# First version of a fused embedding, distance-attention and soft-tree expert kernel on hand-synchronised engines, four batches to a group

A Trainium2 kernel in raw Bass, reviewed for correctness before it was run.

## The reference

~~~python
import numpy as np
import jax
import jax.numpy as jnp
def _softmax(x, axis=-1):
    return jax.nn.softmax(x, axis=axis)
def _gelu(x):
    return jax.nn.gelu(x, approximate=True)
def _silu(x):
    return jax.nn.silu(x)
def _sigmoid(x):
    return jax.nn.sigmoid(x)
def _layernorm(x, axis=-1, eps=1e-05):
    m = jnp.mean(x, axis=axis, keepdims=True)
    v = jnp.var(x, axis=axis, keepdims=True)
    return (x - m) / jnp.sqrt(v + eps)
def _scatter_add(tgt, idx, src, axis=0):
    return tgt.at[idx].add(src)
def _segment_sum(src, seg, n):
    return jax.ops.segment_sum(src, seg, n)
kernel_name = 'mk_lm_tower_d1_tok_ids512_r4_4409b7'
def setup_inputs(seed: int=0):
    np.random.seed(seed)
    _w = jnp.asarray
    def _rec_inputs():
        import jax
        import jax.numpy as jnp
        _rk = jax.random.key(seed)
        x = jax.random.randint(jax.random.fold_in(_rk, 1), (16, 128), 0, 12564, jnp.int32)
        return x
    x = _rec_inputs()
    def _L0_tok_setup():
        import jax, jax.numpy as jnp
        import numpy as np
        VOCAB = 50257
        EMBED = 128
        key = jax.random.key(seed)
        k1, k2 = jax.random.split(key)
        x = jax.random.randint(k1, (8, 512), 0, VOCAB, dtype=jnp.int64 if jax.config.jax_enable_x64 else jnp.int32)
        w = jax.random.normal(k2, (VOCAB, EMBED), dtype=jnp.float32)
        return {'x': x, 'w': w}
    _L0_tok_all = _L0_tok_setup()
    _L0_tok_in = {k: v for k, v in _L0_tok_all.items() if k in ('w',)}
    del _L0_tok_all
    def _L0_attn_setup():
        import jax, jax.numpy as jnp
        import numpy as np
        B, N, IN_F, OUT_F, HEAD_D = (4, 1024, 128, 128, 64)
        THRESHOLD_LAMBDA_MIN = 0.001
        key = jax.random.key(seed)
        kx, kq, kk, kv = jax.random.split(key, 4)
        x = jax.random.normal(kx, (B, N, IN_F), dtype=jnp.float32)
        s = 1.0 / np.sqrt(IN_F)
        Wq = jax.random.uniform(kq, (HEAD_D, IN_F), dtype=jnp.float32, minval=-s, maxval=s)
        Wk = jax.random.uniform(kk, (HEAD_D, IN_F), dtype=jnp.float32, minval=-s, maxval=s)
        Wv = jax.random.uniform(kv, (OUT_F, IN_F), dtype=jnp.float32, minval=-s, maxval=s)
        log_lambda = jnp.zeros((1,), dtype=jnp.float32)
        return {'x': x, 'Wq': Wq, 'Wk': Wk, 'Wv': Wv, 'log_lambda': log_lambda}
    _L0_attn_all = _L0_attn_setup()
    _L0_attn_in = {k: v for k, v in _L0_attn_all.items() if k in ('Wq', 'Wk', 'Wv', 'log_lambda')}
    del _L0_attn_all
    def _L0_ffn_setup():
        import jax, jax.numpy as jnp
        import numpy as np
        DIM, DEPTH, MULT = (128, 3, 4)
        E = 2 ** DEPTH
        HID = MULT * DIM
        B, S = (4, 256)
        def _leaf_probs(flat_x, rw, rb):
            n_tok = flat_x.shape[0]
            leaf = jnp.ones((n_tok, 1), dtype=flat_x.dtype)
            for d in range(DEPTH):
                off, n = (2 ** d - 1, 2 ** d)
                logits = flat_x @ rw[off:off + n].T + rb[off:off + n]
                p = jax.nn.sigmoid(logits)
                leaf = (leaf[:, :, None] * jnp.stack([1.0 - p, p], axis=2)).reshape(n_tok, 2 * n)
            return leaf
        key = jax.random.key(seed)
        ks = jax.random.split(key, 7)
        sd = 1.0 / np.sqrt(DIM)
        sh = 1.0 / np.sqrt(HID)
        return {'x': jax.random.normal(ks[0], (B, S, DIM), dtype=jnp.float32), 'rw': jax.random.normal(ks[1], (E - 1, DIM), dtype=jnp.float32) * sd, 'rb': jax.random.normal(ks[2], (E - 1,), dtype=jnp.float32) * sd, 'w1': jax.random.normal(ks[3], (E, DIM, HID), dtype=jnp.float32) * sd, 'b1': jax.random.normal(ks[4], (E, HID), dtype=jnp.float32) * sd, 'w2': jax.random.normal(ks[5], (E, HID, DIM), dtype=jnp.float32) * sh, 'b2': jax.random.normal(ks[6], (E, DIM), dtype=jnp.float32) * sh}
    _L0_ffn_all = _L0_ffn_setup()
    _L0_ffn_in = {k: v for k, v in _L0_ffn_all.items() if k in ('rw', 'rb', 'w1', 'b1', 'w2', 'b2')}
    del _L0_ffn_all
    return {'x': x, 'L0_tok_w': _L0_tok_in['w'], 'L0_attn_Wq': _L0_attn_in['Wq'], 'L0_attn_Wk': _L0_attn_in['Wk'], 'L0_attn_Wv': _L0_attn_in['Wv'], 'L0_attn_log_lambda': _L0_attn_in['log_lambda'], 'L0_ffn_rw': _L0_ffn_in['rw'], 'L0_ffn_rb': _L0_ffn_in['rb'], 'L0_ffn_w1': _L0_ffn_in['w1'], 'L0_ffn_b1': _L0_ffn_in['b1'], 'L0_ffn_w2': _L0_ffn_in['w2'], 'L0_ffn_b2': _L0_ffn_in['b2']}
def reference(x, L0_tok_w, L0_attn_Wq, L0_attn_Wk, L0_attn_Wv, L0_attn_log_lambda, L0_ffn_rw, L0_ffn_rb, L0_ffn_w1, L0_ffn_b1, L0_ffn_w2, L0_ffn_b2):
    import jax
    import jax.numpy as jnp
    def _L0_tok_ref(x, w):
        import jax, jax.numpy as jnp
        import numpy as np
        VOCAB = 50257
        EMBED = 128
        return jnp.take(w, x, axis=0)
    def _L0_attn_ref(x, Wq, Wk, Wv, log_lambda):
        import jax, jax.numpy as jnp
        import numpy as np
        B, N, IN_F, OUT_F, HEAD_D = (4, 1024, 128, 128, 64)
        THRESHOLD_LAMBDA_MIN = 0.001
        Q = jnp.einsum('bni,di->bnd', x, Wq)
        K = jnp.einsum('bni,di->bnd', x, Wk)
        V = jnp.einsum('bni,oi->bno', x, Wv)
        q_sq = jnp.sum(Q * Q, axis=-1)
        k_sq = jnp.sum(K * K, axis=-1)
        cross = jnp.einsum('bnd,bmd->bnm', Q, K)
        dist_sq = jnp.maximum(q_sq[:, :, None] + k_sq[:, None, :] - 2.0 * cross, 0.0)
        lam = jnp.clip(jnp.exp(log_lambda[0]), THRESHOLD_LAMBDA_MIN, None)
        logits = -dist_sq / (2.0 * lam * lam)
        attn = jax.nn.softmax(logits, axis=-1)
        out = jnp.einsum('bnm,bmo->bno', attn, V)
        return out
    def _L0_ffn_ref(x, rw, rb, w1, b1, w2, b2):
        import jax, jax.numpy as jnp
        import numpy as np
        DIM, DEPTH, MULT = (128, 3, 4)
        E = 2 ** DEPTH
        HID = MULT * DIM
        B, S = (4, 256)
        def _leaf_probs(flat_x, rw, rb):
            n_tok = flat_x.shape[0]
            leaf = jnp.ones((n_tok, 1), dtype=flat_x.dtype)
            for d in range(DEPTH):
                off, n = (2 ** d - 1, 2 ** d)
                logits = flat_x @ rw[off:off + n].T + rb[off:off + n]
                p = jax.nn.sigmoid(logits)
                leaf = (leaf[:, :, None] * jnp.stack([1.0 - p, p], axis=2)).reshape(n_tok, 2 * n)
            return leaf
        b, s, dim = x.shape
        flat_x = x.reshape(b * s, dim)
        leaf_probs = _leaf_probs(flat_x, rw, rb)
        h = jnp.einsum('nd,edh->neh', flat_x, w1) + b1[None]
        h = jax.nn.gelu(h, approximate=False)
        y = jnp.einsum('neh,ehd->ned', h, w2) + b2[None]
        out = jnp.einsum('ned,ne->nd', y, leaf_probs)
        return out.reshape(b, s, dim)
    h = _L0_tok_ref(x, L0_tok_w)
    h = h + _L0_attn_ref(_layernorm(h, axis=-1), L0_attn_Wq, L0_attn_Wk, L0_attn_Wv, L0_attn_log_lambda)
    h = h + _L0_ffn_ref(_layernorm(h, axis=-1), L0_ffn_rw, L0_ffn_rb, L0_ffn_w1, L0_ffn_b1, L0_ffn_w2, L0_ffn_b2)
    return h
_drawn_inputs = setup_inputs
def setup_inputs(seed=0):
    import zlib
    import numpy as np
    out = dict(_drawn_inputs(seed))
    spreads = {}
    factors = {'L0_ffn_rb': 4.41, 'L0_ffn_b2': 3.03}
    for name, (base, spread) in spreads.items():
        noise = np.random.default_rng([zlib.crc32(name.encode()), seed]).standard_normal(out[name].shape)
        drawn = base * np.exp(spread * noise) if base else spread * noise
        out[name] = jnp.asarray(drawn.astype(out[name].dtype))
    for name, factor in factors.items():
        out[name] = (out[name] * factor).astype(out[name].dtype)
    return out
~~~

## The kernel

A first version; none has passed the check yet.

The kernel gathers token embeddings, applies layer norm and negative-squared-distance attention per batch, then mixes eight GELU experts with leaf weights from a three-level sigmoid tree. Sixteen batches run as four groups of 512 tokens. The expert pipeline of group g (16 half-expert units) is interleaved by slots with the attention of group g+1. Expert matmuls use a three-product float32r high/low split for near-fp32 accuracy, and semaphores order every engine by hand.

~~~python
import concourse.bass as bass
from concourse import mybir
from contextlib import ExitStack
def kernel_body(
    nc: bass.Bass,
    x: bass.AP,
    tok_w: bass.AP,
    wq: bass.AP,
    wk: bass.AP,
    wv: bass.AP,
    log_lambda: bass.AP,
    rw: bass.AP,
    rb: bass.AP,
    w1: bass.AP,
    b1: bass.AP,
    w2: bass.AP,
    b2: bass.AP,
    out: bass.AP,
):
    f32 = mybir.dt.float32
    f32r = mybir.dt.float32r
    i32 = mybir.dt.int32
    ALU = mybir.AluOpType
    ACT = mybir.ActivationFunctionType
    AX = mybir.AxisListType
    P = 128
    NB, S = x.shape
    D = tok_w.shape[1]
    HD = wq.shape[0]
    E, _, HID = w1.shape
    NODES = rw.shape[0]
    GB = 4
    G = NB // GB
    N = GB * S
    KT = HID // P
    UT = 2
    UPE = KT // UT
    U = E * UPE
    HS = 4
    AUG = HD + 2
    LN_EPS = 1e-5
    LAM_MIN = 0.001
    ROWS = NODES + E + E * KT
    assert S == P and D == P and N * 4 == 2048 and UPE == 2
    b1_rows = b1.rearrange("e (k p) -> (e k) p", p=P)
    w2_d = w2.rearrange("e (k p) d -> e p k d", p=P)
    out_d = out.rearrange("b p d -> p b d")
    leaf_d = nc.dram_tensor("leaf_scratch", (G, E, N), f32, kind="Internal").ap()
    ctx = ExitStack()
    with ctx:
        def sb(name, shape, dt=f32):
            return ctx.enter_context(nc.sbuf_tensor(name, shape, dt))
        def sem(name):
            return ctx.enter_context(nc.semaphore(name))
        ident = sb("ident", [P, P])
        ids_rows = sb("ids_rows", [32, S], i32)
        ids_cols = sb("ids_cols", [P, 32], i32)
        h = sb("h", [P, NB, D])
        wqk_rows = sb("wqk_rows", [P, D])
        wv_rows = sb("wv_rows", [P, D])
        small_rows = sb("small_rows", [P, D])
        wqkv_t = sb("wqkv_t", [P, 2 * HD + D])
        small_t = sb("small_t", [P, ROWS])
        rb_bc = sb("rb_bc", [P, NODES])
        lam = sb("lam", [P, 6])
        neg_half = sb("neg_half", [P, GB])
        w1_raw = sb("w1_raw", [P, E, HID])
        w2_raw = sb("w2_raw", [P, E, KT, D])
        w1_hi = sb("w1_hi", [P, E, HID], f32r)
        w1_lo = sb("w1_lo", [P, E, HID], f32r)
        w2_hi = sb("w2_hi", [P, E, KT, D], f32r)
        w2_lo = sb("w2_lo", [P, E, KT, D], f32r)
        stats = sb("stats", [P, GB, 6])
        moment = sb("moment", [P, 5, GB])
        mean = sb("mean", [P, GB])
        veps = sb("veps", [P, GB])
        rstd = sb("rstd", [P, GB])
        xn = sb("xn", [P, GB, D])
        xn_t = sb("xn_t", [P, N])
        qk = sb("qk", [P, GB, 2, AUG])
        v = sb("v", [P, GB, D])
        sq = sb("sq", [P, GB, 2, HD])
        q_t = sb("q_t", [AUG, N])
        k_t = sb("k_t", [AUG, N])
        dist = sb("dist", [P, GB, S])
        dmin = sb("dmin", [P, GB])
        ebias = sb("ebias", [P, GB])
        prob = sb("prob", [P, GB, S])
        rowsum = sb("rowsum", [P, GB])
        rinv = sb("rinv", [P, GB])
        prob_t = sb("prob_t", [P, N])
        x_t = sb("x_t", [P, N])
        x_hi = sb("x_hi", [P, N], f32r)
        x_lo = sb("x_lo", [P, N], f32r)
        z = sb("z", [P, GB, NODES])
        th = sb("th", [P, GB, NODES])
        side = sb("side", [P, GB, NODES, 2])
        leaf2 = sb("leaf2", [P, GB, 2, 2])
        leaf3 = sb("leaf3", [P, GB, 4, 2])
        leaf_t = sb("leaf_t", [E, N])
        leaf_bc = sb("leaf_bc", [P, E, N])
        g_full = sb("g_full", [P, 2, UT * N])
        g_hi = sb("g_hi", [P, HS, UT * N], f32r)
        g_lo = sb("g_lo", [P, HS, UT * N], f32r)
        acc = sb("acc", [P, N])
        part = sb("part", [P, 2, N])
        out_sb = sb("out_sb", [P, GB, D])
        hid = [ctx.enter_context(nc.psum_tensor(f"hid{i}", [P, UT * N], f32)) for i in range(2)]
        y = [ctx.enter_context(nc.psum_tensor(f"y{i}", [P, N], f32)) for i in range(2)]
        pa = [ctx.enter_context(nc.psum_tensor(f"pa{i}", [P, N], f32)) for i in range(2)]
        ids_cleared = sem("ids_cleared")
        ids_in = sem("ids_in")
        ids_turned = sem("ids_turned")
        rows_in = sem("rows_in")
        consts_in = sem("consts_in")
        weights_in = [sem(f"weights_in{e}") for e in range(E)]
        gathered_first = sem("gathered_first")
        gathered_rest = sem("gathered_rest")
        ident_zero = sem("ident_zero")
        ident_ready = sem("ident_ready")
        consts_set = sem("consts_set")
        rows_turned = sem("rows_turned")
        proj_ready = sem("proj_ready")
        small_ready = sem("small_ready")
        lam_exp = sem("lam_exp")
        lam_step = sem("lam_step")
        w_hi_done = sem("w_hi_done")
        w_lo_done = sem("w_lo_done")
        ln_stats = sem("ln_stats")
        ln_sums = sem("ln_sums")
        ln_moments = sem("ln_moments")
        ln_var = sem("ln_var")
        ln_rstd = sem("ln_rstd")
        ln_done = sem("ln_done")
        xn_turned = sem("xn_turned")
        xn_t_ready = sem("xn_t_ready")
        qkv_done = sem("qkv_done")
        qk_ready = sem("qk_ready")
        v_ready = sem("v_ready")
        sq_done = sem("sq_done")
        norms_done = sem("norms_done")
        qk_turned = sem("qk_turned")
        q_t_ready = sem("q_t_ready")
        k_t_ready = sem("k_t_ready")
        cross_done = sem("cross_done")
        dist_ready = sem("dist_ready")
        dmin_ready = sem("dmin_ready")
        ebias_ready = sem("ebias_ready")
        prob_ready = sem("prob_ready")
        rinv_ready = sem("rinv_ready")
        prob_turned = sem("prob_turned")
        prob_t_ready = sem("prob_t_ready")
        pv_done = sem("pv_done")
        h_ready = sem("h_ready")
        x_turned = sem("x_turned")
        x_t_ready = sem("x_t_ready")
        x_hi_ready = sem("x_hi_ready")
        x_lo_ready = sem("x_lo_ready")
        router_done = sem("router_done")
        z_ready = sem("z_ready")
        th_ready = sem("th_ready")
        side_ready = sem("side_ready")
        leaf2_ready = sem("leaf2_ready")
        leaf3_ready = sem("leaf3_ready")
        leaf_turned = sem("leaf_turned")
        leaf_t_ready = sem("leaf_t_ready")
        leaf_stored = sem("leaf_stored")
        leaf_first = sem("leaf_first")
        leaf_second = sem("leaf_second")
        up_done = sem("up_done")
        gelu_done = sem("gelu_done")
        g_hi_act = sem("g_hi_act")
        g_hi_dve = sem("g_hi_dve")
        g_lo_done = sem("g_lo_done")
        down_done = sem("down_done")
        mixed = sem("mixed")
        added = sem("added")
        acc_turned = sem("acc_turned")
        out_ready = sem("out_ready")
        out_stored = sem("out_stored")
        rw_t = small_t[:, 0:NODES]
        def b2_t(e):
            return small_t[:, NODES + e:NODES + e + 1]
        def b1_t(e, k):
            c = NODES + E + e * KT + k
            return small_t[:, c:c + 1]
        neg_s = lam[:, 4:5]
        pos_s = lam[:, 5:6]
        def rows(g):
            return h[:, bass.ds(g * GB, GB), :]
        def hi_on_act(u):
            return u % 2 == 0
        def wait_high(engine, g, u):
            alike = [w for w in range(U) if hi_on_act(w) == hi_on_act(u)]
            engine.wait_ge(g_hi_act if hi_on_act(u) else g_hi_dve, g * len(alike) + alike.index(u) + 1)
        block = ctx.enter_context(nc.Block())
        @block.sync
        def _(sp):
            sp.wait_ge(ids_cleared, 1)
            sp.dma_start(ids_rows[0:NB, :], x).then_inc(ids_in, 16)
            sp.dma_start(wqk_rows[0:HD, :], wq).then_inc(rows_in, 16)
            sp.dma_start(wqk_rows[HD:2 * HD, :], wk).then_inc(rows_in, 16)
            sp.dma_start(wv_rows[:, :], wv).then_inc(rows_in, 16)
            sp.dma_start(small_rows[0:NODES, :], rw).then_inc(rows_in, 16)
            sp.dma_start(small_rows[NODES:NODES + E, :], b2).then_inc(rows_in, 16)
            sp.dma_start(small_rows[NODES + E:ROWS, :], b1_rows).then_inc(rows_in, 16)
            for e in range(E):
                sp.dma_start(w1_raw[:, e, :], w1[e, :, :]).then_inc(weights_in[e], 16)
                sp.dma_start(w2_raw[:, e, :, :], w2_d[e, :, :, :]).then_inc(weights_in[e], 16)
            def spread_leaves(n, first):
                sp.wait_ge(leaf_t_ready, n + 1)
                sp.dma_start(leaf_d[bass.ds(n, 1), :, :].rearrange("a e t -> (a e) t"),
                             leaf_t[:, :]).then_inc(leaf_stored, 16)
                sp.wait_ge(leaf_stored, 16 * n + 16)
                for part_of, (done, e0) in enumerate(((leaf_first, 0), (leaf_second, E // 2))):
                    if not first:
                        sp.wait_ge(mixed, (n - 1) * E + e0 + E // 2)
                    src = leaf_d[bass.ds(n, 1), e0:e0 + E // 2, :].rearrange("a e t -> a (e t)")
                    sp.dma_start(leaf_bc[:, e0:e0 + E // 2, :].rearrange("p e t -> p (e t)"),
                                 src.to_broadcast([P, (E // 2) * N])).then_inc(done, 16)
            def store(g):
                sp.wait_ge(out_ready, g + 1)
                sp.dma_start(out_d[:, bass.ds(g * GB, GB), :], out_sb[:, :, :]).then_inc(out_stored, 16)
            spread_leaves(0, True)
            with sp.Fori(0, G - 1) as g:
                spread_leaves(g + 1, False)
                store(g)
            store(G - 1)
            sp.wait_ge(out_stored, 16 * G)
        @block.gpsimd
        def _(pool):
            nc.gpsimd.memset(ident[:, :], 0.0).then_inc(ident_zero, 1)
            nc.gpsimd.memset(neg_half[:, :], -0.5).then_inc(consts_set, 1)
            pool.wait_ge(ident_zero, 1)
            nc.gpsimd.affine_select(out=ident[:, :], in_=ident[:, :], compare_op=ALU.not_equal, fill=1.0,
                                    base=0, pattern=[[-1, P]], channel_multiplier=1).then_inc(ident_ready, 1)
            def gather(b, done):
                nc.gpsimd.indirect_dma_start(
                    out=h[:, b, :], out_offset=None, in_=tok_w,
                    in_offset=bass.IndirectOffsetOnAxis(ap=ids_cols[:, b:b + 1], axis=0)).then_inc(done, 16)
            def inverse_deviation(n, k):
                pool.wait_ge(ln_var, 2 * n + k + 1)
                nc.gpsimd.tensor_tensor(rstd[:, :], veps[:, :], neg_half[:, :], ALU.pow).then_inc(ln_rstd, 1)
            def weights_low(e):
                pool.wait_ge(w_hi_done, e + 1)
                nc.gpsimd.tensor_tensor(w1_lo[:, e, :], w1_raw[:, e, :], w1_hi[:, e, :].bitcast(f32), ALU.subtract)
                nc.gpsimd.tensor_tensor(w2_lo[:, e, :, :], w2_raw[:, e, :, :], w2_hi[:, e, :, :].bitcast(f32),
                                        ALU.subtract).then_inc(w_lo_done, 1)
            def add(g, e):
                pool.wait_ge(mixed, g * E + e + 1)
                if e > 1:
                    pool.wait_ge(added, g * (E - 1) + e - 1)
                nc.gpsimd.tensor_tensor(acc[:, :], acc[:, :], part[:, e % 2, :], ALU.add).then_inc(added, 1)
            pool.wait_ge(ids_turned, 1)
            pool.wait_ge(consts_set, 1)
            for b in range(GB):
                gather(b, gathered_first)
            inverse_deviation(0, 0)
            for e in range(3):
                weights_low(e)
            for b in range(GB, 2 * GB):
                gather(b, gathered_rest)
            inverse_deviation(0, 1)
            for e in range(3, E):
                weights_low(e)
                if e < 5:
                    for b in range(GB * (e - 1), GB * e):
                        gather(b, gathered_rest)
            def slots(g, n, ss, attention):
                for s in ss:
                    if s % 2 == 0 and s > 2:
                        add(g, s // 2 - 1)
                    if attention and s == 2:
                        inverse_deviation(n, 0)
                    if attention and s == 10:
                        inverse_deviation(n, 1)
            with pool.Fori(0, G - 1) as g:
                slots(g, g + 1, range(2, U), True)
                add(g, E - 1)
            slots(G - 1, G, range(2, U), False)
            add(G - 1, E - 1)
        @block.scalar
        def _(act):
            act.dma_start(rb_bc[:, :], rb.rearrange("(a n) -> a n", a=1).to_broadcast([P, NODES])).then_inc(consts_in, 16)
            act.dma_start(lam[:, 0:1], log_lambda.rearrange("(a n) -> a n", a=1).to_broadcast([P, 1])).then_inc(consts_in, 16)
            act.wait_ge(consts_in, 32)
            nc.scalar.activation(lam[:, 1:2], lam[:, 0:1], ACT.Exp).then_inc(lam_exp, 1)
            def turned(n):
                act.wait_ge(xn_turned, n + 1)
                nc.scalar.activation(xn_t[:, :], pa[0][:, :], ACT.Copy).then_inc(xn_t_ready, 1)
            def values(n):
                act.wait_ge(qkv_done, n + 1)
                nc.scalar.activation(v[:, :, :].rearrange("p b d -> p (b d)"), pa[1][:, :], ACT.Copy).then_inc(v_ready, 1)
            def queries(n):
                act.wait_ge(qk_turned, n + 1)
                nc.scalar.activation(q_t[:, :], pa[0][0:AUG, :], ACT.Copy).then_inc(q_t_ready, 1)
            def softmax(n):
                act.wait_ge(ebias_ready, n + 1)
                for b in range(GB):
                    last = nc.scalar.activation(prob[:, b, :], dist[:, b, :], ACT.Exp, bias=ebias[:, b:b + 1],
                                                scale=neg_s, accum_out=rowsum[:, b:b + 1])
                last.then_inc(prob_ready, 1)
            def probs_turned(n):
                act.wait_ge(prob_turned, n + 1)
                nc.scalar.activation(prob_t[:, :], pa[1][:, :], ACT.Copy).then_inc(prob_t_ready, 1)
            def expert_input(n):
                act.wait_ge(x_turned, n + 1)
                nc.scalar.activation(x_t[:, :], pa[1][:, :], ACT.Copy).then_inc(x_t_ready, 1)
            def input_high(n, first):
                act.wait_ge(x_t_ready, n + 1)
                if not first:
                    act.wait_ge(up_done, n * U * UT)
                nc.scalar.activation(x_hi[:, :], x_t[:, :], ACT.Copy).then_inc(x_hi_ready, 1)
            def router_tanh(n):
                act.wait_ge(z_ready, n + 1)
                nc.scalar.activation(th[:, :, :], z[:, :, :], ACT.Tanh, scale=0.5).then_inc(th_ready, 1)
            def leaves_turned(n):
                act.wait_ge(leaf_turned, n + 1)
                nc.scalar.activation(leaf_t[:, :], pa[0][0:E, :], ACT.Copy).then_inc(leaf_t_ready, 1)
            def gelu(g, u, first=False):
                e, kp = u // UPE, u % UPE
                for t in range(UT):
                    act.wait_ge(up_done, (g * U + u) * UT + t + 1)
                    if t == 0 and (not first or u >= 2):
                        act.wait_ge(g_lo_done, g * U + u - 1)
                    last = nc.scalar.activation(g_full[:, u % 2, t * N:(t + 1) * N],
                                                hid[u % 2][:, t * N:(t + 1) * N], ACT.Gelu,
                                                bias=b1_t(e, kp * UT + t))
                last.then_inc(gelu_done, 1)
                if hi_on_act(u):
                    act.wait_ge(gelu_done, g * U + u + 1)
                    if not first or u >= HS:
                        act.wait_ge(down_done, g * U + u - HS + 1)
                    nc.scalar.activation(g_hi[:, u % HS, :], g_full[:, u % 2, :], ACT.Copy).then_inc(g_hi_act, 1)
            turned(0)
            values(0)
            queries(0)
            act.wait_ge(lam_step, 3)
            softmax(0)
            probs_turned(0)
            for e in range(E):
                act.wait_ge(weights_in[e], 32)
                nc.scalar.activation(w1_hi[:, e, :], w1_raw[:, e, :], ACT.Copy)
                nc.scalar.activation(w2_hi[:, e, :, :], w2_raw[:, e, :, :], ACT.Copy).then_inc(w_hi_done, 1)
                if e == 2:
                    expert_input(0)
                    input_high(0, True)
            router_tanh(0)
            leaves_turned(0)
            gelu(0, 0, True)
            gelu(0, 1, True)
            def slots(g, n, ss, attention, first):
                for s in ss:
                    if attention and s == 13:
                        expert_input(n)
                        input_high(n, False)
                    if s + 2 < U:
                        gelu(g, s + 2, first)
                    elif attention:
                        gelu(n, s + 2 - U)
                    if attention:
                        if s == 3:
                            turned(n)
                        if s == 4:
                            values(n)
                        if s == 6:
                            queries(n)
                        if s == 8:
                            softmax(n)
                        if s == 9:
                            probs_turned(n)
                        if s == 14:
                            router_tanh(n)
                        if s == 15:
                            leaves_turned(n)
            slots(0, 1, range(0, 2), False, True)
            with act.Fori(0, G - 1) as g:
                slots(g, g + 1, range(2, U), True, False)
                slots(g + 1, g + 2, range(0, 2), False, False)
            slots(G - 1, G, range(2, U), False, False)
        @block.vector
        def _(dve):
            dve.memset(ids_rows[:, :], 0).then_inc(ids_cleared, 1)
            dve.memset(qk[:, :, 0, HD + 1:HD + 2], 1.0)
            dve.memset(qk[:, :, 1, HD:HD + 1], 1.0)
            dve.wait_ge(ids_in, 16)
            for j in range(S // 32):
                last = dve.transpose(ids_cols[32 * j:32 * j + 32, :], ids_rows[:, 32 * j:32 * j + 32])
            last.then_inc(ids_turned, 1)
            def layer_norm(n, k):
                for b in range(GB):
                    last = dve.bn_stats(stats[:, b, :], h[:, bass.ds(n * GB + b, 1), :].rearrange("p a d -> p (a d)"))
                last.then_inc(ln_stats, 1)
                dve.wait_ge(ln_stats, 2 * n + k + 1)
                dve.tensor_tensor(moment[:, 0, :], stats[:, :, 1], stats[:, :, 4], ALU.add)
                dve.tensor_tensor(moment[:, 1, :], stats[:, :, 1], stats[:, :, 4], ALU.subtract)
                dve.tensor_tensor(moment[:, 2, :], stats[:, :, 2], stats[:, :, 5], ALU.add).then_inc(ln_sums, 1)
                dve.wait_ge(ln_sums, 2 * n + k + 1)
                dve.tensor_scalar(mean[:, :], moment[:, 0, :], 0.5, None, ALU.mult)
                dve.scalar_tensor_tensor(out=moment[:, 3, :], in0=moment[:, 1, :], scalar=0.25, in1=moment[:, 1, :],
                                         op0=ALU.mult, op1=ALU.mult)
                dve.tensor_scalar(moment[:, 4, :], moment[:, 2, :], 1.0 / D, LN_EPS, ALU.mult,
                                  ALU.add).then_inc(ln_moments, 1)
                dve.wait_ge(ln_moments, 2 * n + k + 1)
                dve.tensor_tensor(veps[:, :], moment[:, 3, :], moment[:, 4, :], ALU.add).then_inc(ln_var, 1)
            def normalize(n, k):
                dve.wait_ge(ln_rstd, 2 * n + k + 1)
                for b in range(GB):
                    last = dve.tensor_scalar(xn[:, b, :], h[:, bass.ds(n * GB + b, 1), :].rearrange("p a d -> p (a d)"),
                                             mean[:, b:b + 1], rstd[:, b:b + 1], ALU.subtract, ALU.mult)
                last.then_inc(ln_done, 1)
            def queries_keys(n):
                dve.wait_ge(qkv_done, n + 1)
                dve.tensor_copy(qk[:, :, :, 0:HD],
                                pa[0][:, :].rearrange("p (b j c) -> p b j c", b=GB, j=2)).then_inc(qk_ready, 1)
                dve.wait_ge(qk_ready, n + 1)
                for j, scale in ((0, 1.0), (1, 0.25)):
                    last = dve.scalar_tensor_tensor(out=sq[:, :, j, :], in0=qk[:, :, j, 0:HD], scalar=scale,
                                                    in1=qk[:, :, j, 0:HD], op0=ALU.mult, op1=ALU.mult)
                last.then_inc(sq_done, 1)
                dve.wait_ge(sq_done, n + 1)
                for j in range(2):
                    last = dve.tensor_reduce(qk[:, :, j, HD + j:HD + j + 1], sq[:, :, j, :], AX.X, ALU.add)
                last.then_inc(norms_done, 1)
            def keys(n):
                dve.wait_ge(qk_turned, n + 1)
                dve.tensor_copy(k_t[:, :], pa[1][0:AUG, :]).then_inc(k_t_ready, 1)
            def distances(n):
                dve.wait_ge(cross_done, n + 1)
                dve.tensor_scalar(dist[:, :, :].rearrange("p b m -> p (b m)"), pa[0][:, :], 0.0, None,
                                  ALU.max).then_inc(dist_ready, 1)
                dve.wait_ge(dist_ready, n + 1)
                dve.tensor_reduce(dmin[:, :], dist[:, :, :], AX.X, ALU.min).then_inc(dmin_ready, 1)
                dve.wait_ge(dmin_ready, n + 1)
                dve.tensor_scalar(ebias[:, :], dmin[:, :], pos_s, None, ALU.mult).then_inc(ebias_ready, 1)
            def attend(n):
                dve.wait_ge(prob_ready, n + 1)
                dve.reciprocal(rinv[:, :], rowsum[:, :]).then_inc(rinv_ready, 1)
                dve.wait_ge(rinv_ready, n + 1)
                dve.wait_ge(pv_done, n + 1)
                for b in range(GB):
                    hb = h[:, bass.ds(n * GB + b, 1), :].rearrange("p a d -> p (a d)")
                    last = dve.scalar_tensor_tensor(out=hb, in0=pa[0][:, b * D:(b + 1) * D], scalar=rinv[:, b:b + 1],
                                                    in1=hb, op0=ALU.mult, op1=ALU.add)
                last.then_inc(h_ready, 1)
                dve.wait_ge(gathered_first, 16 * GB)
                dve.wait_ge(h_ready, n + 1)
            def input_low(n, first):
                dve.wait_ge(x_hi_ready, n + 1)
                dve.tensor_tensor(x_lo[:, :], x_t[:, :], x_hi[:, :].bitcast(f32), ALU.subtract).then_inc(x_lo_ready, 1)
            def router_bias(n):
                dve.wait_ge(router_done, n + 1)
                src = pa[0][:, 0:GB * 8].rearrange("p (b c) -> p b c", b=GB)[:, :, 0:NODES]
                dve.tensor_tensor(z[:, :, :], src, rb_bc[:, :].unsqueeze(1).to_broadcast([P, GB, NODES]),
                                  ALU.add).then_inc(z_ready, 1)
            def leaves(n):
                dve.wait_ge(th_ready, n + 1)
                dve.tensor_scalar(side[:, :, :, 0], th[:, :, :], -0.5, 0.5, ALU.mult, ALU.add)
                dve.tensor_scalar(side[:, :, :, 1], th[:, :, :], 0.5, 0.5, ALU.mult, ALU.add).then_inc(side_ready, 1)
                dve.wait_ge(side_ready, n + 1)
                dve.tensor_tensor(leaf2[:, :, :, :], side[:, :, 0, :].unsqueeze(3).to_broadcast([P, GB, 2, 2]),
                                  side[:, :, 1:3, :], ALU.mult).then_inc(leaf2_ready, 1)
                dve.wait_ge(leaf2_ready, n + 1)
                dve.tensor_tensor(leaf3[:, :, :, :],
                                  leaf2[:, :, :, :].rearrange("p b i j -> p b (i j)").unsqueeze(3).to_broadcast([P, GB, 4, 2]),
                                  side[:, :, 3:7, :], ALU.mult).then_inc(leaf3_ready, 1)
            def split(g, u, first=False):
                if not hi_on_act(u):
                    dve.wait_ge(gelu_done, g * U + u + 1)
                    if not first or u >= HS:
                        dve.wait_ge(down_done, g * U + u - HS + 1)
                    dve.tensor_copy(g_hi[:, u % HS, :], g_full[:, u % 2, :]).then_inc(g_hi_dve, 1)
                wait_high(dve, g, u)
                dve.tensor_tensor(g_lo[:, u % HS, :], g_full[:, u % 2, :], g_hi[:, u % HS, :].bitcast(f32),
                                  ALU.subtract).then_inc(g_lo_done, 1)
            def mix(g, e, first=False):
                dve.wait_ge(down_done, g * U + UPE * (e + 1))
                if e == 0:
                    dve.wait_ge(leaf_first, 16 * g + 16)
                    if not first:
                        dve.wait_ge(acc_turned, g)
                if e == E // 2:
                    dve.wait_ge(leaf_second, 16 * g + 16)
                if e > 2:
                    dve.wait_ge(added, g * (E - 1) + e - 2)
                dst = acc[:, :] if e == 0 else part[:, e % 2, :]
                dve.scalar_tensor_tensor(out=dst, in0=y[e % 2][:, :], scalar=b2_t(e), in1=leaf_bc[:, e, :],
                                         op0=ALU.add, op1=ALU.mult).then_inc(mixed, 1)
            def finish(g, first=False):
                dve.wait_ge(acc_turned, g + 1)
                if not first:
                    dve.wait_ge(out_stored, 16 * g)
                dve.tensor_tensor(out_sb[:, :, :], pa[1][:, :].rearrange("p (b d) -> p b d", b=GB), rows(g),
                                  ALU.add).then_inc(out_ready, 1)
            dve.wait_ge(rows_turned, 1)
            wt = pa[0][:, 0:2 * HD + D]
            dve.tensor_copy(wqkv_t[:, 0:HD], wt[:, 0:HD])
            dve.tensor_scalar(wqkv_t[:, HD:2 * HD], wt[:, HD:2 * HD], -2.0, None, ALU.mult)
            dve.tensor_copy(wqkv_t[:, 2 * HD:], wt[:, 2 * HD:]).then_inc(proj_ready, 1)
            dve.tensor_copy(small_t[:, :], pa[0][:, 2 * P:2 * P + ROWS]).then_inc(small_ready, 1)
            dve.wait_ge(lam_exp, 1)
            dve.tensor_scalar(lam[:, 2:3], lam[:, 1:2], LAM_MIN, 2.0 ** 0.5, ALU.max, ALU.mult).then_inc(lam_step, 1)
            dve.wait_ge(lam_step, 1)
            dve.tensor_tensor(lam[:, 3:4], lam[:, 2:3], lam[:, 2:3], ALU.mult).then_inc(lam_step, 1)
            dve.wait_ge(gathered_first, 16 * GB)
            layer_norm(0, 0)
            dve.wait_ge(lam_step, 2)
            dve.reciprocal(lam[:, 5:6], lam[:, 3:4]).then_inc(consts_set, 1)
            dve.wait_ge(consts_set, 2)
            dve.tensor_scalar(lam[:, 4:5], lam[:, 5:6], -1.0, None, ALU.mult).then_inc(lam_step, 1)
            normalize(0, 0)
            queries_keys(0)
            keys(0)
            distances(0)
            attend(0)
            layer_norm(0, 1)
            normalize(0, 1)
            input_low(0, True)
            router_bias(0)
            leaves(0)
            split(0, 0, True)
            split(0, 1, True)
            def slots(g, n, ss, attention, first):
                for s in ss:
                    if s % 2 == 0 and s > 0:
                        mix(g, s // 2 - 1, first)
                    if s == 0 and not first:
                        mix(g - 1, E - 1)
                    if attention:
                        if s == 2:
                            dve.wait_ge(gathered_rest, 16 * (NB - GB))
                            layer_norm(n, 0)
                            normalize(n, 0)
                        if s == 4:
                            queries_keys(n)
                        if s == 6:
                            keys(n)
                        if s == 7:
                            distances(n)
                        if s == 10:
                            attend(n)
                            layer_norm(n, 1)
                            normalize(n, 1)
                        if s == 13:
                            input_low(n, False)
                            router_bias(n)
                        if s == 14:
                            leaves(n)
                    if s == 1 and not first:
                        finish(g - 1)
                    if s + 2 < U:
                        split(g, s + 2, first)
                    elif attention:
                        split(n, s + 2 - U)
            slots(0, 1, range(0, 2), False, True)
            with dve.Fori(0, G - 1) as g:
                slots(g, g + 1, range(2, U), True, False)
                slots(g + 1, g + 2, range(0, 2), False, False)
            slots(G - 1, G, range(2, U), False, False)
            mix(G - 1, E - 1)
            finish(G - 1)
        @block.tensor
        def _(pe):
            mm, turn = nc.tensor.matmul, nc.tensor.transpose
            pe.wait_ge(ident_ready, 1)
            pe.wait_ge(rows_in, 16 * 6)
            turn(pa[0][:, 0:P], wqk_rows[:, :], ident[:, :])
            turn(pa[0][:, P:2 * P], wv_rows[:, :], ident[:, :])
            turn(pa[0][:, 2 * P:2 * P + ROWS], small_rows[0:ROWS, :], ident[0:ROWS, 0:ROWS]).then_inc(rows_turned, 1)
            def norm_turned(n, k):
                pe.wait_ge(ln_done, 2 * n + k + 1)
                dst = pa[k]
                for b in range(GB):
                    last = turn(dst[:, b * P:(b + 1) * P], xn[:, b, :], ident[:, :])
                last.then_inc((xn_turned, x_turned)[k], 1)
            def project(n, first=False):
                pe.wait_ge(xn_t_ready, n + 1)
                if not first:
                    pe.wait_ge(out_ready, n - 1)
                for b in range(GB):
                    tok = slice(b * P, (b + 1) * P)
                    mm(pa[0][:, tok], xn_t[:, tok], wqkv_t[:, 0:2 * HD], start=True, stop=True)
                    last = mm(pa[1][:, tok], xn_t[:, tok], wqkv_t[:, 2 * HD:], start=True, stop=True)
                last.then_inc(qkv_done, 1)
            def qk_turn(n):
                pe.wait_ge(v_ready, n + 1)
                pe.wait_ge(norms_done, n + 1)
                for j in range(2):
                    for b in range(GB):
                        last = turn(pa[j][0:AUG, b * P:(b + 1) * P], qk[:, b, j, :], ident[:, :])
                last.then_inc(qk_turned, 1)
            def distances(n):
                pe.wait_ge(q_t_ready, n + 1)
                pe.wait_ge(k_t_ready, n + 1)
                for b in range(GB):
                    last = mm(pa[0][:, b * P:(b + 1) * P], q_t[:, b * P:(b + 1) * P], k_t[:, b * P:(b + 1) * P],
                              start=True, stop=True)
                last.then_inc(cross_done, 1)
            def probs_turn(n):
                pe.wait_ge(prob_ready, n + 1)
                for b in range(GB):
                    last = turn(pa[1][:, b * P:(b + 1) * P], prob[:, b, :], ident[:, :])
                last.then_inc(prob_turned, 1)
            def attend(n):
                pe.wait_ge(prob_t_ready, n + 1)
                for b in range(GB):
                    last = mm(pa[0][:, b * D:(b + 1) * D], prob_t[:, b * P:(b + 1) * P], v[:, b, :], start=True, stop=True)
                last.then_inc(pv_done, 1)
            def router(n):
                pe.wait_ge(x_t_ready, n + 1)
                for b in range(GB):
                    last = mm(pa[0][:, 8 * b:8 * b + NODES], x_t[:, b * P:(b + 1) * P], rw_t, start=True, stop=True)
                last.then_inc(router_done, 1)
            def leaf_turn(n):
                pe.wait_ge(leaf3_ready, n + 1)
                for b in range(GB):
                    last = turn(pa[0][0:E, b * P:(b + 1) * P], leaf3[:, b, :, :].rearrange("p i j -> p (i j)"), ident[:, :])
                last.then_inc(leaf_turned, 1)
            def up(g, u, first=False):
                e, kp = u // UPE, u % UPE
                if kp == 0:
                    pe.wait_ge(w_hi_done, e + 1)
                    pe.wait_ge(w_lo_done, e + 1)
                if u == 0:
                    pe.wait_ge(x_hi_ready, g + 1)
                    pe.wait_ge(x_lo_ready, g + 1)
                if not first or u >= 2:
                    pe.wait_ge(gelu_done, g * U + u - 1)
                for t in range(UT):
                    k = kp * UT + t
                    dst = hid[u % 2][:, t * N:(t + 1) * N]
                    w_hi, w_lo = w1_hi[:, e, k * P:(k + 1) * P], w1_lo[:, e, k * P:(k + 1) * P]
                    mm(dst, w_hi, x_hi[:, :], start=True, stop=False)
                    mm(dst, w_lo, x_hi[:, :], start=False, stop=False)
                    mm(dst, w_hi, x_lo[:, :], start=False, stop=True).then_inc(up_done, 1)
            def down(g, u, first=False):
                e, kp = u // UPE, u % UPE
                dst = y[e % 2][:, :]
                wait_high(pe, g, u)
                if kp == 0 and (not first or e >= 2):
                    pe.wait_ge(mixed, g * E + e - 1)
                for t in range(UT):
                    k = kp * UT + t
                    mm(dst, w2_hi[:, e, k, :], g_hi[:, u % HS, t * N:(t + 1) * N], start=k == 0, stop=False)
                    mm(dst, w2_lo[:, e, k, :], g_hi[:, u % HS, t * N:(t + 1) * N], start=False, stop=False)
                pe.wait_ge(g_lo_done, g * U + u + 1)
                for t in range(UT):
                    k = kp * UT + t
                    last = mm(dst, w2_hi[:, e, k, :], g_lo[:, u % HS, t * N:(t + 1) * N], start=False, stop=k == KT - 1)
                last.then_inc(down_done, 1)
            def sum_turn(g):
                pe.wait_ge(added, (g + 1) * (E - 1))
                for b in range(GB):
                    last = turn(pa[1][:, b * P:(b + 1) * P], acc[:, b * P:(b + 1) * P], ident[:, :])
                last.then_inc(acc_turned, 1)
            pe.wait_ge(small_ready, 1)
            norm_turned(0, 0)
            pe.wait_ge(proj_ready, 1)
            project(0, True)
            qk_turn(0)
            distances(0)
            probs_turn(0)
            attend(0)
            norm_turned(0, 1)
            router(0)
            up(0, 0, True)
            leaf_turn(0)
            up(0, 1, True)
            def slots(g, n, ss, attention, first):
                for s in ss:
                    if s + 2 < U:
                        up(g, s + 2, first)
                    elif attention:
                        up(n, s + 2 - U)
                    if attention:
                        if s == 3:
                            norm_turned(n, 0)
                        if s == 4:
                            project(n)
                        if s == 6:
                            qk_turn(n)
                        if s == 7:
                            distances(n)
                        if s == 9:
                            probs_turn(n)
                        if s == 10:
                            attend(n)
                        if s == 12:
                            norm_turned(n, 1)
                        if s == 13:
                            router(n)
                        if s == 15:
                            leaf_turn(n)
                    if s == 1 and not first:
                        sum_turn(g - 1)
                    down(g, s, first)
            slots(0, 1, range(0, 2), False, True)
            with pe.Fori(0, G - 1) as g:
                slots(g, g + 1, range(2, U), True, False)
                slots(g + 1, g + 2, range(0, 2), False, False)
            slots(G - 1, G, range(2, U), False, False)
            sum_turn(G - 1)
_INS = ['x', 'L0_tok_w', 'L0_attn_Wq', 'L0_attn_Wk', 'L0_attn_Wv', 'L0_attn_log_lambda',
        'L0_ffn_rw', 'L0_ffn_rb', 'L0_ffn_w1', 'L0_ffn_b1', 'L0_ffn_w2', 'L0_ffn_b2']
_OUTS = [((16, 128, 128), 'float32')]
def kernel(**inputs):
    import numpy as _np
    import concourse.bacc as _bacc
    from concourse import mybir as _mybir
    from concourse.bass_utils import run_bass_kernel_spmd as _run
    nc = _bacc.Bacc("TRN2", target_bir_lowering=False, num_devices=1)
    arrays, args = {}, []
    for name in _INS:
        a = _np.ascontiguousarray(inputs[name])
        arrays[f"in_{name}_dram"] = a
        args.append(nc.dram_tensor(f"in_{name}_dram", a.shape, _mybir.dt.from_np(a.dtype), kind="ExternalInput").ap())
    for i, (shape, dtype) in enumerate(_OUTS):
        dt = _mybir.dt.from_np(_np.dtype(dtype))
        args.append(nc.dram_tensor(f"out_{i}_dram", shape, dt, kind="ExternalOutput").ap())
    kernel_body(nc, *args)
    r = _run(nc, [arrays], core_ids=[0])
    got = tuple(r.results[0][f"out_{i}_dram"] for i in range(len(_OUTS)))
    return got[0]
~~~

## The check

The check is the build for the chip, then a run in the instruction-level simulator with its race detector on. The run must end, and the outputs must be finite and agree with the reference within bounds. The ways it can end:

A. it passes
B. a data race: two accesses to the same memory (SBUF, PSUM or DRAM) that nothing orders, a PSUM bank conflict among them
C. a semaphore race: a wait that different increments can meet, or an increment or clear that is not ordered with a wait and can change what the wait sees
D. deadlock or hang: instructions wait on each other for ever, whether the build finds the cycle, the simulator stops, or the run times out
E. NaN or inf turns up in an output or on the way
F. wrong values: finite, but they differ from the reference by more than the check allows
G. a read of memory that was never written or still holds another tile's data, or an access out of bounds
H. the build refuses the kernel: no space, an operand or instruction that the hardware rules do not allow, or a check of the builder such as low-precision accumulation
I. the chip stops the program with an error

## The review, before the run

**Space.** The SBUF tensors sum to about 205,700 bytes per partition, under the roughly 208 KiB that the Trainium skill's SBUF page leaves on trn2. PSUM is exactly eight banks: `hid` 2×2, `y` 2, `pa` 2. There are 77 semaphores.

**hid banks.** `up` for u waits `gelu_done` ≥ g·16+u−1, so gelu(u−2) has read the slot. ACT reads half t=0 while PE writes half t=1, which is another bank. Safe.

**g_full, g_hi, g_lo.**
- gelu(u) waits `g_lo_done` ≥ g·16+u−1, which is split(u−2).
- The writer of `g_hi[u%4]` waits `down_done` ≥ g·16+u−3, which is down(u−4).
- For even u, `g_lo` inherits that order through `wait_high`.
- Separate `g_hi_act` and `g_hi_dve` counters (8 per group each) match the `alike.index(u)` arithmetic.

**y, acc, part.**
- down at kp=0 waits `mixed` ≥ g·8+e−1, which is mix(e−2).
- mix(e>2) waits `added` ≥ g·7+e−2, the last reader of that `part` slot.
- mix(g,0) waits `acc_turned` ≥ g, which also covers `part` across groups.

**pa banks.**
- pa[1]: `project` waits `out_ready` ≥ n−1, so finish(n−2) has read the previous sum. `sum_turn` at slot 1 follows `router`, which waited for `x_t_ready`.
- pa[0]: `norm_turned(n,0)` has no direct wait on `leaves_turned`. DVE reaches normalize(n,0) only after mix(g,0) waited `leaf_first`, and SP issues that load only after `leaf_t_ready`. Closed.

**leaf_t, leaf_bc.** ACT never waits `leaf_stored`. The next `leaves_turned` depends on DVE `leaves`, which follows mix(g,0) and its `leaf_first` wait, so the store has landed. The broadcasts wait `mixed` at (n−1)·8+4 and (n−1)·8+8.

**x_hi, x_lo.** `input_high` waits `up_done` ≥ n·32, all ups of the previous group. up(g,15) comes first in PE slot 13, before `router`, so there is no cycle. `x_lo` follows `x_hi_ready`.

**Startup cycle.** Pool's inverse_deviation(0,1) sits behind weights_low(0..2), which needs `w_hi_done` ≥ 3. ACT delivers three before `expert_input(0)`. No cycle.

**Slots.** Tracing slots 2 to 15 and 0 to 1 across PE, ACT, DVE, Pool and SP, each wait is met by work in the same slot or an earlier one. Pool's add4 precedes inv(n,1) at slot 10, and mix(g,4) precedes `attend` on DVE.

**Two incrementers on one semaphore.** `consts_set` is raised by Pool's memset and by DVE's reciprocal. Pool waits for 1 before it gathers, and DVE's increment follows `gathered_first` ≥ 64. So that wait can only be met by the memset. DVE's wait for 2 needs both.

**DMA counts.** Shared counters are awaited at their totals: `rows_in` 96, `gathered_first` 64, `gathered_rest` 192, `weights_in` 32. `leaf_first`, `leaf_second`, `leaf_stored` and `out_stored` have one transfer in flight.

**Same-engine hazards.** DVE chains wait on their own semaphores (`ln_stats`, `qk_ready`, `sq_done`, `dist_ready`, `side_ready`). `small_t` in `mix` is ordered through PE's `small_ready` wait and `down_done`. Pool's adds wait on `added`.

**Layout and numerics.**
- Q is augmented with [qsq, 1] and −2K with [1, ksq]; the product is the squared distance. Factor 0.25 on (−2K)² gives ksq.
- Both constant columns of `qk` are memset, so nothing unwritten is read.
- Layer norm merges even and odd statistics as M2/D + 0.25·(m1−m2)².
- Leaf order 2i+j matches the reference. The tanh form equals the sigmoid.
- Each accumulation has its own bank, with `start` only at the first product.

**Least trusted.** Operand acceptance at build: Pool `ALU.pow` through `tensor_tensor`, float32r outputs on Pool, the int32 32×32 DVE transpose, and `tensor_reduce` given both [P,GB,1] and [P,GB] outputs. Many register-valued waits add some risk. After that comes the bn_stats field order.

Chances: A 0.68, B 0.06, C 0.04, D 0.03, E 0.02, F 0.05, G 0.02, H 0.09, I 0.01.

Forecast: A

## The result

The version passed the check.

## Why

The run settles that the kernel builds, ends, raises no race, and stays finite within bounds. There is no run with a wait removed, so the reasons below come from the code, and each slip named is not run.

**Expert ring.** `g_full` has two slots, `g_hi` and `g_lo` four.
- `act.wait_ge(g_lo_done, g * U + u - 1)` makes GELU u wait for split u−2, the last reader of its `g_full` slot. That split itself waited through `wait_high` for the high half.
- `down_done` ≥ g·16+u−3 means down u−4 is finished, which frees the `g_hi` and `g_lo` slots.
- One less in the `g_lo_done` count would let GELU u overwrite a slot that split u−2 may still read. The `down_done` count has a second order behind it: PE issues up u after down u−3, and GELU u waits for up u.

High halves alternate between ACT and DVE, and each engine has its own counter. With eight even and eight odd units per group, `g * len(alike) + alike.index(u) + 1` is exact. A single shared counter could have been met by the other engine's increment.

**acc and part.** For e > 2, `dve.wait_ge(added, g * (E - 1) + e - 2)` names add e−2, the last reader of `part[:, e % 2, :]`. Experts 1 and 2 have no such wait. They are covered because mix 0 waits `acc_turned` ≥ g, and `sum_turn` had waited for all 7·g adds.

**pa across groups.** Each attention stage's PE write waits on a semaphore that follows the last read of the bank.
- The indirect case is `norm_turned(n, 0)` over `leaves_turned(g)`, where n = g+1. In DVE order, mix(g, 0) stands before `normalize(n, 0)` and waits `leaf_first`. SP issues that load after `sp.wait_ge(leaf_t_ready, n + 1)` for the same group's leaves, so the ACT read is done.
- Moving the layer norm ahead of that mix would remove this chain. A second one would remain: up(g, 4), in PE slot 2, waits for GELU 2 of group g, which ACT runs after `leaves_turned(g)`.
- For pa[1], `pe.wait_ge(out_ready, n - 1)` holds the projection until `finish(n-2)` has read the previous sum.

**Startup.** In ACT's loop over e, the third `w_hi_done` increment comes before `expert_input(0)`. In Pool's order, `weights_low(2)` comes before `inverse_deviation(0, 1)`. ACT therefore gives Pool what it needs before ACT waits for the second layer norm, which needs that inverse deviation. With `expert_input(0)` placed after e == 1, ACT would wait for `x_turned` with `w_hi_done` at 2, while Pool waited for 3. Neither could go on.

**x_hi reuse.** `act.wait_ge(up_done, n * U * UT)` needs the last up of the old group, u = 15, which itself needs GELU 13. ACT runs GELU 13 in slot 11 and `input_high` in slot 13. Placed ahead of GELU 13, the wait would never be met.

**Token ids.** Only 16 rows of `ids_rows` come from the DMA, but the 32×32 transposes read 32. `dve.memset(ids_rows[:, :], 0)` writes the rest, and the DMA waits `ids_cleared`. Without the memset the transposes would read bytes never written.

**Numbers.** The augmented columns give |q|² + |k|² − 2q·k in one product, and 0.25 corrects the norm of −2K. Subtracting the row minimum through `ebias` keeps the exponent at or below about zero. Each accumulation of several products sits alone in its bank with `start` on the first product only, so no second clear falls inside a group; the Trainium skill's PSUM page says such a clear would make the next product overwrite.

**Not settled.** The error margin is not shown, nor whether the low-half products are needed for the bound. No run shows which waits are redundant. The repeated `dve.wait_ge(gathered_first, 16 * GB)` in DVE's `attend` is already met when reached, and its need is unknown.

## On a chip

The skill's ScalarE page says the activation tables approximate to per-function budgets and measures exp off by up to 165 ULP. The pass leaves open real timing on the PSUM banks, where the PSUM page says two engines on one bank and quadrant at once end in an error; the waits quoted above are meant to rule that out, and no chip run is shown.

## The review in hindsight

The forecast was right. What decided it was counting waits against the last reader of each ring slot, and following order through a third engine where no direct wait exists: "DVE reaches normalize(n,0) only after mix(g,0) waited `leaf_first`, and SP issues that load only after `leaf_t_ready`."

The startup check was also worked with numbers: three `w_hi_done` increments delivered before ACT's first blocking wait on the second layer norm.

One real gap remains. The single-copy attention buffers `xn`, `xn_t`, `v`, `q_t`, `k_t`, `prob`, `prob_t` and `x_t` get no line of their own, although each is overwritten in every group, `xn` twice. They do hold. For example, `values(n)` rewrites `v` only after `qkv_done` of group n, which PE raises after its earlier `attend`; and `expert_input(n)` rewrites `x_t` after `x_turned`, which PE raises after the earlier `router` and after waiting for `ln_done`, which DVE raises after the earlier `input_low`. The statement on slots is likewise a summary that a reader cannot recheck without redoing the trace.

The place named least trusted, operand acceptance at build, turned out to be accepted. Reading the code alone could not have closed it.

## What to carry to other kernels

In a hand-synchronised pipeline, find the last reader of every reused slot and check that the wait's number names that reader's increment, at the first, second and last trip and across the group boundary. Where a writer has no direct wait on a reader, follow the chain through the other engines in code order before calling it a race, check that each step between engines is a semaphore raised at completion, and note which code move would break it. Code order on one engine does not by itself make an earlier write visible to a later read. Give each engine its own counter when two engines produce alternating items. For every blocking wait, check that the waiting engine has already issued whatever the other side needs.
